# A change to a kernel

A Trainium2 kernel in raw Bass. Each change is traced through the code before it is run; then its result is given, and at the end why.

## The inputs

From the reference program:

~~~python
kernel_name = 'mk_gnn_preln_d4_gnn_r8_953ea3'
~~~

The reference program's inputs, by name, type and shape:

~~~text
x: float32 [12500, 16]
src: int32 [400000]
dst: int32 [400000]
edge_attr_8: float32 [400000, 8]
node_vec1: float32 [12500, 1]
L0_gnn_W1: float32 [16, 96]
L0_gnn_a_src1: float32 [3, 32]
L0_gnn_a_dst1: float32 [3, 32]
L0_gnn_b1: float32 [96]
L0_gnn_W2: float32 [96, 32]
L0_gnn_a_src2: float32 [1, 32]
L0_gnn_a_dst2: float32 [1, 32]
L0_gnn_b2: float32 [32]
L0_gnn_Wf: float32 [32, 16]
L0_gnn_bf: float32 [16]
L1_gnn_W1: float32 [64, 32]
L1_gnn_b1: float32 [64]
L1_gnn_W2: float32 [16, 64]
L1_gnn_b2: float32 [16]
L2_gnn_W_msg_tp: float32 [16, 8, 16]
L2_gnn_W_msg_lin: float32 [16, 16]
L2_gnn_W_upd_tp: float32 [16, 16, 16]
L2_gnn_W_upd_lin: float32 [16, 16]
L3_gnn_pre_w1: float32 [16, 256]
L3_gnn_pre_b1: float32 [256]
L3_gnn_pre_w2: float32 [256, 256]
L3_gnn_pre_b2: float32 [256]
L3_gnn_conv_w: float32 [256, 256]
L3_gnn_conv_b: float32 [256]
L3_gnn_post_w1: float32 [512, 256]
L3_gnn_post_b1: float32 [256]
L3_gnn_post_w2: float32 [256, 16]
L3_gnn_post_b2: float32 [16]
~~~

## The kernel

This version passes the check below. Parts that the changes do not touch are left out, as marked.

~~~python
from contextlib import ExitStack
import concourse.bass as bass
from concourse import mybir
# ... lines 4 to 9 stand in the diff
ds = bass.ds
P = 128
N = 12500
E = 400000
D = 16
EP = E // P
NT = -(-N // P)
NP = NT * P
CH = 125
NCH = EP // CH
SUB = 25
FULL = N // NT
REST = N - FULL * NT
BIG = 1e30
HID = 256
ACCS = 5
MT2 = 40
# ... lines 27 to 32 stand in the diff
    return ap.to_broadcast(shape)
class Chain:
    def __init__(self, eng, sem, base=0):
        self.eng, self.sem, self.base, self.n = eng, sem, base, 0
    def __call__(self, ins):
        ins.then_inc(self.sem, 1)
        self.n += 1
        self.eng.wait_ge(self.sem, self.base + self.n)
def chunks(eng, count, peel, body, ring=2, tail=0):
    assert (count - peel - tail) % ring == 0
    for k in range(peel):
        body(k, k % ring)
    with eng.Fori(0, (count - peel - tail) // ring) as i:
        for j in range(ring):
            body(i * ring + (peel + j), (peel + j) % ring)
    for k in range(count - tail, count):
        body(k, k % ring)
def held(eng, *values):
    return [v if isinstance(v, int) else eng.snap(v) for v in values]
def first(k, n):
    return isinstance(k, int) and k < n
class Kernel:
# ... lines 55 to 58 left out
    def sb(self, name, shape, dt=F32, ctx=None):
        self.uid += 1
        return (ctx or self.ctx).enter_context(self.nc.sbuf_tensor(f"{name}_{self.uid}", shape, dt))
    def ps(self, name, shape, ctx):
        self.uid += 1
        return ctx.enter_context(self.nc.psum_tensor(f"{name}_{self.uid}", shape, F32))
    def sem(self, name, ctx):
        self.uid += 1
        s = ctx.enter_context(self.nc.semaphore(f"{name}_{self.uid}"))
        if s.num in self.sem_seen:
            self.sem_old.append(s)
        self.sem_seen.add(s.num)
        return s
# ... lines 72 to 80 left out
    def dram(self, name, shape, dt=F32):
        return self.nc.dram_tensor(name, shape, dt, kind="Internal").ap()
    def setup(self):
        nc, t = self.nc, self.t
        sb = self.sb
# ... lines 86 to 92 stand in the diff
        self.end_i = sb("end_i", [P, NT], I32)
        self.start_i = sb("start_i", [P, NT], I32)
# ... lines 95 to 101 left out
        self.tail = sb("last_rows", [P, HID])
        self.counts = sb("counts", [P, NT])
        self.order_w = sb("order_weights", [P, 3])
# ... lines 105 to 110 stand in the diff
        self.acc_pe = self.dram("acc_matmul", (NP, D))
        self.acc = [self.dram(f"acc{i}", (NP + P, D)) for i in range(ACCS)]
        with ExitStack() as c:
# ... lines 114 to 121 left out
            s_in, s_dve, s_pool, s_pe = (self.sem(x, c) for x in ("loaded", "dve_done", "pool_done", "pe_done"))
            s_z, s_x, s_samp, s_prep = (self.sem(x, c) for x in ("zeroed", "x_loaded", "samples_written", "prepared"))
# ... lines 124 to 129 stand in the diff
                def _(sp):
                    sp.dma_start(dsti[:], t["dst"].rearrange("(p c) -> p c", p=P)).then_inc(s_in, 16)
                    sp.dma_start(self.sidx[:], t["src"].rearrange("(p c) -> p c", p=P)).then_inc(s_in, 16)
                    sp.wait_ge(s_dve, 2)
# ... lines 134 to 152 left out
                def _(v):
                    v.memset(self.X[:], 0.0).then_inc(s_dve, 1)
                    v.memset(zer[:], 0.0).then_inc(s_dve, 1)
                    v.wait_ge(s_in, 32)
# ... lines 157 to 163 stand in the diff
                    v.wait_ge(s_pool, 5)
# ... lines 165 to 170 stand in the diff
                    pe.wait_ge(s_dve, 3)
                    pe.matmul(pq[:, 0:P], bcast(dstf[:, 0:1], [P, P]), self.ident[:], start=True, stop=True)
                    pe.matmul(pq[:, P:2 * P], bcast(dstf[:, EP - 1:EP], [P, P]), self.ident[:], start=True, stop=True).then_inc(s_pe, 1)
# ... lines 174 to 177 left out
            part = sb("part", [P, NT + 1], F32, c)
# ... lines 179 to 185 left out
            pos = sb("pos", [P, NT], F32, c)
# ... lines 187 to 192 stand in the diff
            wm, wb = sb("column_masks", [P, 3], F32, c), sb("powers", [P, 4], F32, c)
            wi = sb("power_bits", [P, 2], I32, c)
            with self.block() as block:
# ... lines 196 to 275 left out
                def _(pe):
# ... lines 277 to 294 stand in the diff
                    for s in range(3):
# ... lines 296 to 337 left out
    def linear(self, X, K, W, M, Y, bias=None, add=False):
        nc = self.nc
        C, GT = {16: (7, 14), 32: (2, 14), 48: (2, 2)}.get(K, (1, 7))
        groups, turns = NT // GT, GT // C
        KC, MC = C * K, C * M
# ... lines 343 to 417 left out
    def table(self, T, width, tab, starts=None, col=0, w=0):
# ... lines 419 to 435 left out
    def fixup(self, rows, W, tail, heads=0):
# ... lines 437 to 445 left out
            M = sb("maxima", [P, 1 + P])
            T = sb("scratch", [P, P])
            U = sb("scratch2", [P, P])
            neg = sb("neg", [P, P])
# ... lines 450 to 537 left out
    def node_rows(self, rows, R, Y):
        nc = self.nc
        with ExitStack() as c:
            s_g = self.dsem("node_rows")
            with self.block() as block:
                @block.gpsimd
                def _(g):
                    for i in range(NT):
# ... lines 546 to 570 stand in the diff
            s_st = [sem(f"starts_in{b}") for b in range(2)]
            s_g = [self.dsem(f"gathered{b}") for b in range(2)]
            s_o = [sem(f"rows_out{b}") for b in range(2)]
            s_used, s_v, s_e, s_x, s_done, s_pass = (sem(x) for x in (
# ... lines 575 to 579 left out
            HG, HR, HC = 5, 4, 60
# ... lines 581 to 587 left out
            OL = [sb(f"low_onehot{b}", [P, HG, P], BF16) for b in range(HR)]
            OH = [sb(f"high_onehot{b}", [P, HG, NT], BF16) for b in range(HR)]
# ... lines 590 to 625 stand in the diff
                        w(v.tensor_copy(lowf, low))
                        w(v.tensor_scalar(low, idx, 7, None, ALU.logical_shift_right))
                        w(v.tensor_copy(highf, low))
                    def onehots(ob, a):
                        v.tensor_tensor(OL[ob][:], bcast(io[:].unsqueeze(1), [P, HG, P]),
                                        bcast(LOf[:, a:a + HG].unsqueeze(2), [P, HG, P]), ALU.is_equal)
                        v.tensor_tensor(OH[ob][:], bcast(io[:, 0:NT].unsqueeze(1), [P, HG, NT]),
                                        bcast(HIf[:, a:a + HG].unsqueeze(2), [P, HG, NT]), ALU.is_equal).then_inc(s_oh, 1)
                    if part == 0:
                        each = lambda t: t[:].rearrange("p (k c) -> p k c", c=HG)
                        src_bits(w0, self.sidx[:].rearrange("p (k c) -> p k c", c=CH)[:, :, 2 * HC:CH], each(LO), each(LOf), each(HIf))
                        for q in range(EARLY):
# ... lines 638 to 654 stand in the diff
                        w(v.tensor_copy(ST[0][:, 0, :], D0[:, ad_col:ad_col + heads]) if first(k, 1) else
                          v.tensor_copy(M[:, :, 0:1], last_m[:].unsqueeze(2)))
                        for h in range(heads):
# ... lines 658 to 664 stand in the diff
                        if first(k, 1):
                            v.tensor_copy(M[:, :, 0:1], last_m[:].unsqueeze(2))
                        for h in range(heads):
                            ins = v.tensor_tensor_scan(M[:, h, 1:1 + CH], ng, EE[:, h, :], last_m[:, h:h + 1], ALU.add, ALU.max)
# ... lines 669 to 720 stand in the diff
                    @block.vector
# ... lines 722 to 728 stand in the diff
                    @block.vector
                    def _(v):
                        v.tensor_tensor(self.counts[:], self.counts[:], hp[:, 0:NT], ALU.add).then_inc(s1, 1)
                        v.wait_ge(s2, 1)
                        v.tensor_copy(cT[0:NT, :], hp[0:NT, P:2 * P]).then_inc(s1, 1)
# ... lines 734 to 738 left out
                    def _(sp):
                        sp.wait_ge(s1, 2)
                        sp.dma_start(hd.rearrange("(a b) -> a b", b=P), cT[0:NT, :]).then_inc(s3, 16)
                        sp.wait_ge(s3, 16)
# ... lines 743 to 748 stand in the diff
# ... lines 749 to 753 left out
            x = sb("exps", [P, 2, NT, heads])
# ... lines 755 to 800 left out
    def layer0(self):
        nc, t = self.nc, self.t
        F2 = 32
        with ExitStack() as c:
# ... lines 805 to 844 left out
            S1 = sb("S1", [P, NT, 3 * D])
            with ExitStack() as c2:
# ... lines 847 to 850 left out
                with self.block() as block:
                    @block.vector
                    def _(v):
                        v.tensor_copy(T1[:, :, 0:3], Y[:, :, 0:3])
# ... lines 855 to 861 stand in the diff
            S2 = S1[:].rearrange("p t f -> p (t f)")[:, 0:NT * F2].rearrange("p (t f) -> p t f", f=F2)
            with ExitStack() as c2:
                T2 = self.sb("T2", [P, NT, F2 + 2], F32, c2)
                with ExitStack() as c3:
                    Y1 = self.sb("Y1", [P, NT, 96], F32, c3)
                    self.linear(S1, 3 * D, W1b[:], 96, Y1, bias=b1[:])
# ... lines 868 to 874 stand in the diff
                @block.vector
                def _(v):
                    v.tensor_tensor(S2, S2, bcast(b2[:].unsqueeze(1), [P, NT, F2]), ALU.add).then_inc(s_b, 1)
# ... lines 878 to 885 left out
        sb, sem = (lambda n, s, d=F32: self.sb(n, s, d, c)), (lambda n: self.sem(n, c))
# ... lines 887 to 893 left out
        o.s_eq, o.s_sum, o.s_sv, o.s_ixs, o.s_chunk, o.s_pass, o.s_sp = (sem(x) for x in (
            "equality_ready", "sums_ready", "sums_copied", "sum_rows_ready", "chunk_added", "pool_passed", "rows_passed"))
# ... lines 896 to 901 left out
        at, used = held(sp, k * CH + j * o.width * ACCS, k * o.sums + self.row_groups(o, j - 2))
# ... lines 903 to 905 left out
        src = self.src_rows.rearrange("(o c) p -> o c p", o=1)[:, ds(at, n * ACCS), :]
# ... lines 907 to 916 left out
        j, at = g // o.width, g % o.width * ACCS
# ... lines 918 to 924 left out
    def tile_buffers(self, c, o, mt, onehot, lanes=2):
        sb, sem = (lambda n, s, d=F32: self.sb(n, s, d, c)), (lambda n: self.sem(n, c))
        o.mt, o.OW, o.ring, o.lanes = mt, onehot, len(onehot), lanes
        o.LOI = sb("src_bits", [P, mt], I32)
        o.LO = [sb(f"src_row{b}", [P, mt]) for b in range(2)]
        o.H8 = sb("src_lane", [P, mt])
# ... lines 931 to 941 left out
    def src_bits(self, v, w, o, src, b):
        w(v.tensor_copy(o.LOI[:], src))
        w(v.tensor_scalar(o.LOI[:], o.LOI[:], 7, None, ALU.bitwise_and))
        w(v.tensor_copy(o.H8[:], o.LOI[:]))
        w(v.tensor_copy(o.LOI[:], src))
        w(v.tensor_scalar(o.LOI[:], o.LOI[:], 3, None, ALU.logical_shift_right))
        w(v.tensor_copy(o.LO[b][:], o.LOI[:]))
    def lanes(self, v, w, o):
        w(v.tensor_tensor(o.E8[:], bcast(self.iota_f[:, 0:8].unsqueeze(1), [P, o.mt, 8]),
                          bcast(o.H8[:].unsqueeze(2), [P, o.mt, 8]), ALU.is_equal))
# ... lines 952 to 981 left out
        for part in range(PARTS):
# ... lines 983 to 1038 left out
    def sum_accumulators(self, A, parts, clear, rows=None, Y=None):
# ... lines 1040 to 1154 left out
    def sheaf_edges(self, rows, W1z, W2b, b1, b2):
# ... lines 1156 to 1159 left out
        with ExitStack() as c:
# ... lines 1161 to 1169 left out
            Q = sb("products", [P, CH, 2 * D])
# ... lines 1171 to 1213 left out
            with self.block() as block:
                @block.sync
                def _(sp):
                    def load(k, b):
                        at, before, last = held(sp, k * CH, k - 1, k * 1)
                        if not first(k, 2):
                            sp.wait_ge(s_used, before)
                        sp.dma_start(IX[b][:], srcv[:, ds(at, CH)]).then_inc(s_ix[b], 16)
                        if not first(k, 1):
                            sp.wait_ge(s_stu, last)
                        sp.dma_start(ST[:], stv[:, ds(at, CH), :]).then_inc(s_st, 16)
                    def step(k, b):
                        for j in range(o.loads):
                            if j == 2 and not (isinstance(k, int) and k == NCH - 1):
                                load(k + 1, 1 - b)
                            self.rows_in(sp, o, k, b, j)
# ... lines 1230 to 1352 left out
                def _(v):
# ... lines 1354 to 1361 left out
                    def compute(k, b):
# ... lines 1363 to 1373 left out
                        for f in range(D):
                            ins = v.tensor_tensor_scan(XY[:, 0:CH, D + f], sm, ST[:, :, 1 + f], DL[1 - b][:, f:f + 1], ALU.mult, ALU.add)
# ... lines 1376 to 1382 stand in the diff
                        self.src_bits(v, w, o, srcc[:, SC:CH], b)
                        w(v.tensor_scalar(o.LN[b][:], o.LO[b][:], -1.0, None, ALU.mult))
                        v.sem_inc(o.s_lo, 1)
# ... lines 1386 to 1459 left out
    def layer2(self):
# ... lines 1461 to 1463 left out
        with ExitStack() as c:
# ... lines 1465 to 1491 left out
            with ExitStack() as c2:
                A = self.sb("src_sums", [P, NT, D], F32, c2)
                B = self.sb("messages", [P, NT, D], F32, c2)
                OP = self.sb("outer", [P, NT, P], F32, c2)
                U = self.sb("update", [P, NT, D], F32, c2)
# ... lines 1497 to 1521 left out
    def message_edges(self, Wm, NE_):
        nc = self.nc
        W = D + 1
        norm = (D * NE_) ** -0.5
        with ExitStack() as c:
# ... lines 1527 to 1532 stand in the diff
            D0 = sb("first_dst_rows", [P, W])
# ... lines 1534 to 1547 left out
            s_in = [sem(f"inputs_in{b}") for b in range(2)]
            s_used, s_v, s_pm, s_t, s_pt, s_m, s_ms = (sem(x) for x in (
                "inputs_used", "dve_chain", "outer_ready", "transposed", "transposed_copied", "message_ready", "message_copied"))
            s_d0 = self.dsem("first_dst_in")
            GR, GS = -(-CH // 4), o.sums
# ... lines 1553 to 1558 stand in the diff
                def _(sp):
                    def load(k, b, used):
                        at, before = held(sp, k * CH, used)
                        if not first(k, 2):
                            sp.wait_ge(s_used, before)
# ... lines 1564 to 1569 stand in the diff
                                load(k + 1, 1 - b, k * 1)
                            self.rows_in(sp, o, k, b, j)
# ... lines 1572 to 1607 left out
                    def products(k, b):
                        for s in range(GR + 1):
                            if s < GR:
                                transposes(k, b, s)
                            if s >= 1:
                                second(k, b, s - 1)
                            for g in range(GS):
                                if need[g] + 2 == s:
                                    sums(k, g)
                            if s >= 1 and not first(k, 1):
                                for i in tiles[s - 1]:
                                    self.tile_sum(pe, o, k - 1, 1 - b, i)
# ... lines 1620 to 1640 left out
                    def step(k, b):
                        for s in range(GR + 1):
                            if s < GR:
                                n = min(4, CH - 4 * s)
                                r = (b + s) % 2
                                a.wait_ge(s_t, k * GR + (s + 1))
                                if not first(k, 1) or s >= 2:
                                    a.wait_ge(s_m, k * GR + (s - 1))
                                nc.scalar.activation(PT[r][:, 0:n * P], tp[r][:, 0:n * P], ACT.Copy).then_inc(s_pt, 1)
                            if s >= 1:
                                silu(k, s - 1)
                            for g in range(GS):
                                if need[g] + 2 == s:
                                    sums_out(k, b, g)
                            if s < GR and not first(k, 1):
                                if s == 0:
                                    a.wait_ge(o.s_lo, k * 1)
                                for i in tiles[s]:
                                    self.onehot_act(a, o, k - 1, 1 - b, i)
# ... lines 1660 to 1664 left out
                def _(v):
                    w0 = Chain(v, s_v)
# ... lines 1667 to 1669 left out
# ... lines 1670 to 1683 stand in the diff
                        for f in range(D):
                            ins = v.tensor_tensor_scan(XF[b][:, :, f], sm, ST[b][:, :, 1 + f], XF[1 - b][:, CH - 1, f:f + 1], ALU.mult, ALU.add)
# ... lines 1686 to 1781 left out
            s_sp = sem("sp_passed")
# ... lines 1783 to 1883 left out
        RING = 4
        count = EP // SUB
# ... lines 1886 to 1902 left out
                    def load(k, b):
                        at, stored, done = held(sp, k * SUB, turn(k, b, 32) - 32, k - (RING - 2))
                        if not first(k, RING):
                            sp.wait_ge(s_o[b], stored)
                            sp.sem_inc(s_sp, 1)
                            sp.wait_ge(s_done, done)
                            sp.sem_inc(s_sp, 1)
                        sp.dma_start(IX[b][:], srcv[:, ds(at, SUB)]).then_inc(s_ix[b], 16)
# ... lines 1911 to 1966 left out
            s_sp = sem("sp_passed")
# ... lines 1968 to 1974 left out
                    def load(g, i):
                        at, used = held(sp, g * 1, g - 1)
                        if not first(g, 2):
                            sp.wait_ge(s_1, used)
                            sp.sem_inc(s_sp, 1)
                        sp.dma_start(HD[i][:].rearrange("p m n -> p (m n)").unsqueeze(1), hidv[:, ds(at, 1), :]).then_inc(s_hd[i], 16)
# ... lines 1981 to 2087 left out
~~~

## The check

Each version is built for the chip and then run in the instruction-level simulator with its race detector on. The run must end, and the outputs must be finite and agree with the reference within bounds. A version can fail by a data race, a semaphore race, a deadlock, NaN or inf, wrong values, a read of memory that it has not written, or a refusal by the build. The simulator fills memory that was never written with NaN and refuses most reads of bytes that still belong to an earlier tile.

## Change 1, to the kernel above

~~~diff
--- before.py
+++ after.py
@@ -4,6 +4,7 @@
 F32 = mybir.dt.float32
 I32 = mybir.dt.int32
 BF16 = mybir.dt.bfloat16
+F16 = mybir.dt.float16
 ALU = mybir.AluOpType
 ACT = mybir.ActivationFunctionType
 AX = mybir.AxisListType
@@ -27,6 +28,8 @@
 MT = 55
 PARTS = 3
 Q8 = NP // 8
+CODES = -(-Q8 // P)
+BLK = 4
 EQC = CH - MT2
 assert EP * P == E and NCH * CH == EP and EQC % ACCS == 0 and MT >= MT2 and (CH - MT) % ACCS == 0
 def bcast(ap, shape):
@@ -86,7 +89,6 @@
         self.ident = sb("ident", [P, P])
         self.lower = sb("lower", [P, P])
         self.same = sb("same", [P, EP])
-        self.srcf = sb("srcf", [P, EP])
         self.sidx = sb("sidx", [P, EP], I32)
         self.X = sb("X", [P, NT, D])
         self.H = sb("H", [P, NT, D])
@@ -105,6 +107,7 @@
         self.order_t = sb("order_tests", [P, 3])
         self.iota_f = sb("iota_f", [P, P])
         self.src_rows = self.dram("src_rows", (EP, P))
+        self.code_rows = self.dram("src_code_rows", (EP, 2 * P), F16)
         self.starts3 = self.dram("starts3", (E + NP, 3))
         self.starts1 = self.dram("starts1", (E + NP, 1))
         self.starts17 = self.dram("starts17", (E + NP, D + 1))
@@ -124,6 +127,8 @@
             pq = self.ps("bc", [P, 512], c)
             NB = EP // SUB
             samp = sb("samp", [P, NB], F32, c)
+            bits = sb("src_bits", [P, EP], I32, c)
+            srcf, codef, lanef = (sb(n, [P, EP], F32, c) for n in ("srcf", "src_code", "src_lane"))
             samples = self.dram("samples", (P, NB))
             with self.block() as block:
                 @block.sync
@@ -157,7 +162,7 @@
                     v.tensor_copy(dstf[:], dsti[:]).then_inc(s_dve, 1)
                     v.wait_ge(s_dve, 3)
                     v.tensor_copy(samp[:], dstf[:, 0:EP:SUB]).then_inc(s_dve, 1)
-                    v.tensor_copy(self.srcf[:], self.sidx[:])
+                    v.tensor_copy(srcf[:], self.sidx[:])
                     v.tensor_copy(self.dst0_i[:], dsti[:, 0:1])
                     v.memset(self.same[:, 0:1], 0.0)
                     v.tensor_tensor(self.same[:, 1:EP], dstf[:, 1:EP], dstf[:, 0:EP - 1], ALU.is_equal)
@@ -165,6 +170,13 @@
                     v.tensor_copy(self.iota_f[:], ifi[:])
                     v.tensor_copy(io[:], ioi[:])
                     v.tensor_copy(pf[:], pi[:]).then_inc(s_dve, 1)
+                    v.tensor_scalar(bits[:], self.sidx[:], 3, None, ALU.logical_shift_right).then_inc(s_dve, 1)
+                    v.wait_ge(s_dve, 6)
+                    v.tensor_copy(codef[:], bits[:]).then_inc(s_dve, 1)
+                    v.wait_ge(s_dve, 7)
+                    v.tensor_scalar(bits[:], self.sidx[:], 7, None, ALU.bitwise_and).then_inc(s_dve, 1)
+                    v.wait_ge(s_dve, 8)
+                    v.tensor_copy(lanef[:], bits[:]).then_inc(s_dve, 1)
                 @block.tensor
                 def _(pe):
                     pe.wait_ge(s_pool, 7)
@@ -187,6 +199,7 @@
             s_v, s_i, s_g2u = (self.sem(x, c) for x in ("dve_chain", "indices", "samples_used"))
             s_g2, s_g3 = self.dsem("samples_in"), self.dsem("edges_in")
             turned = [sb(f"src_turned{i}", [P, P], F32, c) for i in range(2)]
+            turned16 = [sb(f"src_code_turned{i}", [P, 2, P], F16, c) for i in range(2)]
             tps = [self.ps(f"src_turned_ps{i}", [P, 512], c) for i in range(2)]
             s_tp, s_tc = self.sem("src_turned", c), self.sem("src_turned_copied", c)
             s_to = [self.sem(f"src_rows_out{i}", c) for i in range(2)]
@@ -277,18 +290,24 @@
                     for k in range(NCH):
                         if k >= 2:
                             pe.wait_ge(s_tc, k - 1)
-                        pe.transpose(tps[k % 2][0:CH, 0:P], self.srcf[:, k * CH:(k + 1) * CH], self.ident[:]).then_inc(s_tp, 1)
+                        for i, values in enumerate((srcf, codef, lanef)):
+                            last = pe.transpose(tps[k % 2][0:CH, i * P:(i + 1) * P], values[:, k * CH:(k + 1) * CH], self.ident[:])
+                        last.then_inc(s_tp, 1)
                 @block.scalar
                 def _(a):
                     for k in range(NCH):
                         a.wait_ge(s_tp, k + 1)
                         if k >= 2:
-                            a.wait_ge(s_to[k % 2], 16 * (k // 2))
-                        nc.scalar.activation(turned[k % 2][0:CH, :], tps[k % 2][0:CH, 0:P], ACT.Copy).then_inc(s_tc, 1)
+                            a.wait_ge(s_to[k % 2], 32 * (k // 2))
+                        nc.scalar.activation(turned[k % 2][0:CH, :], tps[k % 2][0:CH, 0:P], ACT.Copy)
+                        nc.scalar.activation(turned16[k % 2][0:CH, :, :], tps[k % 2][0:CH, P:3 * P].rearrange("p (a b) -> p a b", b=P),
+                                             ACT.Copy).then_inc(s_tc, 1)
                         a.wait_ge(s_tc, k + 1)
                         a.dma_start(self.src_rows[k * CH:(k + 1) * CH, :], turned[k % 2][0:CH, :]).then_inc(s_to[k % 2], 16)
+                        a.dma_start(self.code_rows[k * CH:(k + 1) * CH, :],
+                                    turned16[k % 2][0:CH, :, :].rearrange("p a b -> p (a b)")).then_inc(s_to[k % 2], 16)
                     for i in range(2):
-                        a.wait_ge(s_to[i], 16 * ((NCH + 1 - i) // 2))
+                        a.wait_ge(s_to[i], 32 * ((NCH + 1 - i) // 2))
                 @block.gpsimd
                 def _(g):
                     g.wait_ge(s_i, 1)
@@ -546,25 +565,41 @@
                         g.indirect_dma_start(Y[:, i, :], None, rows, bass.IndirectOffsetOnAxis(
                             ap=self.end_i[:, i:i + 1], axis=0)).then_inc(s_g, 16)
                     g.wait_ge(s_g, 16 * NT)
-    def gat_edges(self, tab, WT, heads, F, starts, rows, ad_col, part):
+    def gat_edges(self, tab, WT, heads, F, starts, rows, ad_col, part, spare, load_alpha):
         nc = self.nc
         W = heads * (F + 1)
         R = W + heads
+        HF = heads + F
+        PX = (36, 20)[part]
+        PC = CH - PX
+        NB = PX // BLK
+        HALVES = 8 * F // P
+        LPH = 8 // HALVES
+        RING = (3, 2)[part]
+        FH = 16
+        units = heads * F // FH
+        assert NB * BLK == PX and (2 * NB) % RING == 0
         with ExitStack() as c:
             sb, sem = (lambda n, s, d=F32: self.sb(n, s, d, c)), (lambda n: self.sem(n, c))
-            by_head = lambda t, n: t[:, 0:heads * n].rearrange("p (h c) -> p h c", h=heads)
-            neg = sb("neg", [P, EP])
+            by_head = lambda t, n: t.rearrange("p (h c) -> p h c", h=heads)
+            neg = [sb(f"neg{b}", [P, CH]) for b in range(2)]
             IX = [sb(f"src_index{b}", [P, CH], I32) for b in range(2)]
             G = [sb(f"gathered{b}", [P, CH, WT]) for b in range(2)]
             ST = [sb(f"start_values{b}", [P, CH, heads]) for b in range(2)]
-            AD = by_head(self.ps("alpha_dst", [P, 512], c), CH)
+            if heads > 1:
+                banks = [self.ps(n, [P, 512], c) for n in ("alpha_dst", "maxima", "weights")]
+                at = [0, 0, 0]
+            else:
+                banks = [self.ps("alpha_dst_maxima_weights", [P, 512], c)] * 3
+                at = [0, CH, 2 * CH + 1]
+            AD = by_head(banks[0][:, at[0]:at[0] + heads * CH], CH)
             EE = sb("scores", [P, heads, CH])
-            M = by_head(self.ps("maxima", [P, 512], c), 1 + CH)
-            XP = by_head(self.ps("weights", [P, 512], c), CH)
+            M = by_head(banks[1][:, at[1]:at[1] + heads * (1 + CH)], 1 + CH)
+            XP = by_head(banks[2][:, at[2]:at[2] + heads * CH], CH)
             XD = sb("decays", [P, heads, CH])
             last_ad = sb("last_alpha_dst", [P, heads])
             last_m = sb("last_maxima", [P, heads])
-            PR = sb("products", [P, F, CH])
+            PR = sb("products", [P, FH, CH])
             OUT = [sb(f"scanned{b}", [P, CH, R]) for b in range(2)]
             D0 = sb("first_dst_rows", [P, WT])
             s_ix = [sem(f"index_in{b}") for b in range(2)]
@@ -590,36 +625,96 @@
             hp = self.ps("histogram", [P, 512], c)
             s_io, s_oh, s_ohu = (sem(x) for x in ("iota", "onehots_ready", "onehots_used"))
             assert NT * P >= N and NT <= P and GROUPS % HR == 0 and 2 * HC + HG == CH
+            TB = sb("table_parts", [P, PARTS, CODES, 8 * F], BF16)
+            spare_at = CODES * BLK * P // 2
+            CO = [spare[:, 0:spare_at].bitcast(BF16).rearrange("p (t e) -> p t e", e=BLK * P),
+                  sb("code_onehot1", [P, CODES, BLK * P], BF16)[:]]
+            MK = [spare[:, spare_at + i * BLK * P:spare_at + (i + 1) * BLK * P] for i in range(2)]
+            MK += [sb(f"masked{i}", [P, BLK * P])[:] for i in range(2, 2 * HALVES)]
+            TF = OUT[0][:].rearrange("p c r -> p (c r)")[:, 0:CODES * 8 * F].rearrange("p (t x) -> p t x", t=CODES)
+            CR = [sb(f"code_rows{i}", [P, BLK, 2, P], F16) for i in range(RING)]
+            cid, cidi = sb("code_of", [P, CODES]), sb("code_of_int", [P, CODES], I32)
+            hid, hidi = sb("lane_of", [P, HALVES]), sb("lane_of_int", [P, 1], I32)
+            WS = sb("select_weights", [F, HF])
+            SEL = sb("select", [P, HF])
+            REP = spare[0:F, spare_at + 2 * BLK * P:spare_at + 2 * BLK * P + P]
+            gp = [self.ps(f"lanes_ps{i}", [P, 512], c) for i in range(2 * HALVES)]
+            gq = self.ps("picked_ps", [P, 512], c)
+            (s_tz, s_tf, s_tb, s_al, s_se, s_sel, s_og, s_gp, s_mk, s_gq, s_gc, s_sp) = (sem(x) for x in (
+                "table_cleared", "table_in", "table_split", "alpha_in", "select_weights_ready", "select_ready",
+                "codes_ready", "lanes_ready", "masked_ready", "picked_ready", "picked_copied", "sp_passed"))
+            s_cr = [sem(f"code_rows_in{i}") for i in range(RING)]
+            crow = self.code_rows.rearrange("(o c) x -> o c x", o=1)
             with self.block() as block:
                 @block.sync
                 def _(sp):
+                    sp.wait_ge(s_tz, 1)
+                    feat = tab[:, heads:HF]
+                    for t_ in range(CODES):
+                        m = min(P, Q8 - t_ * P)
+                        sp.dma_start(TF[0:m, t_, :].rearrange("p (h f) -> p h f", f=F),
+                                     feat[t_ * 8 * P:(t_ * P + m) * 8, :].rearrange("(p h) f -> p h f", h=8)).then_inc(s_tf, 16)
+                    load_alpha(sp, WS, s_al)
                     def load(k, b):
                         at, used = held(sp, k * CH, k - 1)
                         if not first(k, 2):
                             sp.wait_ge(s_used, used)
+                            sp.sem_inc(s_sp, 1)
                         sp.dma_start(IX[b][:], srcv[:, ds(at, CH)]).then_inc(s_ix[b], 16)
                         sp.dma_start(ST[b][:], stv[:, ds(at, CH), :]).then_inc(s_st[b], 16)
-                    chunks(sp, NCH, 3, load)
+                    def codes(k, b, q):
+                        i = ((1 - b) * NB + q) % RING
+                        at, picked = held(sp, k * CH + PC + q * BLK, (k - 1) * NB + (q - RING + 1))
+                        if not first(k, 2) or q >= RING:
+                            sp.wait_ge(s_mk, picked)
+                            sp.sem_inc(s_sp, 1)
+                        sp.dma_start(CR[i][:].rearrange("p c a e -> p c (a e)"),
+                                     bcast(crow[:, ds(at, BLK), :], [P, BLK, 2 * P])).then_inc(s_cr[i], 16)
+                    def step(k, b):
+                        if not (isinstance(k, int) and k == NCH - 1):
+                            load(k + 1, 1 - b)
+                            for q in range(NB):
+                                codes(k + 1, 1 - b, q)
+                    load(0, 0)
+                    chunks(sp, NCH, 2, step, tail=1)
                 @block.gpsimd
                 def _(g):
                     g.iota(ioi[:], pattern=[[1, P]], base=0, channel_multiplier=0).then_inc(s_io, 1)
+                    g.iota(cidi[:], pattern=[[P, CODES]], base=0, channel_multiplier=1).then_inc(s_io, 1)
+                    g.iota(hidi[:], pattern=[[0, 1]], base=0, channel_multiplier=1).then_inc(s_io, 1)
                     g.indirect_dma_start(D0[:], None, tab, bass.IndirectOffsetOnAxis(ap=self.dst0_i[:], axis=0)).then_inc(s_d0, 16)
                     def gather(k, b):
                         g.wait_ge(s_ix[b], (k - b) * 8 + 16)
                         g.sem_inc(s_pass, 1)
-                        for j in range(CH):
+                        for j in range(CH if first(k, 1) else PC):
                             g.indirect_dma_start(G[b][:, j, :], None, tab, bass.IndirectOffsetOnAxis(
                                 ap=IX[b][:, j:j + 1], axis=0)).then_inc(s_g[b], 16)
                     chunks(g, NCH, 3, gather)
                 @block.vector
                 def _(v):
                     w0 = Chain(v, s_v)
-                    v.tensor_scalar(neg[:], self.same[:], 1.0, BIG, ALU.subtract, ALU.mult)
+                    v.memset(TF[:, CODES - 1, :], 0.0).then_inc(s_tz, 1)
                     v.memset(last_ad[:], 0.0)
                     v.memset(last_m[:], -BIG)
                     w0(v.memset(OUT[1][:], 0.0))
-                    v.wait_ge(s_io, 1)
+                    v.wait_ge(s_io, 3)
                     w0(v.tensor_copy(io[:], ioi[:]))
+                    w0(v.tensor_copy(cid[:], cidi[:]))
+                    w0(v.tensor_scalar(hidi[:], hidi[:], F.bit_length() - 1, None, ALU.logical_shift_right))
+                    w0(v.tensor_copy(hid[:, 0:1], hidi[:]))
+                    if HALVES > 1:
+                        w0(v.tensor_scalar(hid[:, 1:2], hid[:, 0:1], float(LPH), None, ALU.add))
+                    v.tensor_copy(REP.rearrange("p (a f) -> p a f", f=F), bcast(self.ident[0:F, 0:F].unsqueeze(1), [F, P // F, F]))
+                    v.wait_ge(s_al, 16)
+                    v.tensor_copy(WS[:, heads:HF], self.ident[0:F, 0:F]).then_inc(s_se, 1)
+                    v.wait_ge(s_sel, 1)
+                    w0(v.tensor_copy(SEL[:], gq[:, 0:HF]))
+                    v.wait_ge(s_tf, 16 * CODES)
+                    for i in range(PARTS):
+                        w0(v.tensor_copy(TB[:, i], TF))
+                        if i < PARTS - 1:
+                            w0(v.tensor_tensor(TF, TF, TB[:, i], ALU.subtract))
+                    v.sem_inc(s_tb, 1)
                     K = [0]
                     def src_bits(w, idx, low, lowf, highf):
                         w(v.tensor_scalar(low, idx, P - 1, None, ALU.bitwise_and))
@@ -638,17 +733,37 @@
                             if q >= HR:
                                 v.wait_ge(s_ohu, q - HR + 1)
                             onehots(q % HR, q * HG)
-                    def count_src(k, w):
-                        src_bits(w, self.sidx[:, ds(k * CH + part * HC, HC)], LO[:, 0:HC], LOf[:, 0:HC], HIf[:, 0:HC])
-                        for q in range(GROUPS):
+                    def lanes(k, b, s):
+                        if isinstance(k, int) and k == NCH - 1:
+                            return
+                        if s >= 2:
+                            n, q = b * NB + s - 2, s - 2
+                            v.wait_ge(s_gp, k * NB + (q + 1))
+                            lane = CR[n % RING][:, :, 1, :]
+                            for h in range(HALVES):
+                                ins = v.scalar_tensor_tensor(MK[(n % 2) * HALVES + h].rearrange("p (c e) -> p c e", e=P), lane, hid[:, h:h + 1],
+                                                             gp[(n % 2) * HALVES + h][:].rearrange("p (c e) -> p c e", e=P), ALU.is_equal, ALU.mult)
+                            ins.then_inc(s_mk, 1)
+                        if s < NB:
+                            n = b * NB + s
+                            v.wait_ge(s_cr[n % RING], self.ring_loads(k, b, s, NB, RING))
+                            if s < 2 and not first(k, 1):
+                                v.wait_ge(s_gp, k * NB + (s - 1))
+                            code = CR[n % RING][:, :, 0, :]
+                            for t_ in range(CODES):
+                                ins = v.tensor_scalar(CO[n % 2][:, t_, :].rearrange("p (c e) -> p c e", e=P), code, cid[:, t_:t_ + 1], None, ALU.is_equal)
+                            ins.then_inc(s_og, 1)
+                    def count_src(k, q0, q1):
+                        for q in range(q0, q1):
                             if not first(k, 1) or q >= HR or EARLY:
                                 v.wait_ge(s_ohu, k * GROUPS + (EARLY + q - HR + 1))
                             onehots((EARLY + q) % HR, q * HG)
                     def compute(k, b):
                         w = Chain(v, s_v, w0.n + k * K[0] if not first(k, 1) else w0.n)
-                        sm, ng = self.same[:, ds(k * CH, CH)], neg[:, ds(k * CH, CH)]
+                        sm, ng = self.same[:, ds(k * CH, CH)], neg[b][:]
                         m = k * 8 + 16 - 8 * b if not isinstance(k, int) else 16 * (k // 2 + 1)
-                        count_src(k, w)
+                        w(v.tensor_scalar(ng, sm, 1.0, BIG, ALU.subtract, ALU.mult))
+                        src_bits(w, self.sidx[:, ds(k * CH + part * HC, HC)], LO[:, 0:HC], LOf[:, 0:HC], HIf[:, 0:HC])
                         v.wait_ge(s_st[b], m)
                         if first(k, 1):
                             v.wait_ge(s_d0, 16)
@@ -658,7 +773,11 @@
                             ins = v.tensor_tensor_scan(AD[:, h, :], sm, ST[b][:, :, h], last_ad[:, h:h + 1], ALU.mult, ALU.add)
                         w(ins)
                         w(v.tensor_copy(last_ad[:].unsqueeze(2), AD[:, :, CH - 1:CH]))
-                        v.wait_ge(s_g[b], m * CH)
+                        lanes(k, b, 0)
+                        lanes(k, b, 1)
+                        v.wait_ge(s_g[b], m * PC + (16 * PX if b == 0 else 0))
+                        if not first(k, 1):
+                            v.wait_ge(s_gc, k * NB)
                         w(v.tensor_tensor(EE[:], AD, G[b][:, :, 0:heads].rearrange("p c h -> p h c"), ALU.add))
                         w(v.tensor_scalar(XP, EE[:], 0.2, None, ALU.mult))
                         w(v.tensor_tensor(EE[:], EE[:], XP, ALU.max))
@@ -669,52 +788,112 @@
                         w(ins)
                         w(v.tensor_tensor(XD[:], M[:, :, 0:CH], bcast(ng.unsqueeze(1), [P, heads, CH]), ALU.add))
                         v.tensor_tensor(XD[:], XD[:], M[:, :, 1:1 + CH], ALU.subtract)
-                        v.tensor_tensor(XP, EE[:], M[:, :, 1:1 + CH], ALU.subtract).then_inc(s_e, 1)
                         v.tensor_copy(last_m[:].unsqueeze(2), M[:, :, CH:CH + 1])
                         if not first(k, 2):
                             v.wait_ge(s_o[b], m - 16)
                         w(v.tensor_copy(OUT[b][:, :, W:R], M[:, :, 1:1 + CH].rearrange("p h c -> p c h")))
+                        v.tensor_tensor(XP, EE[:], M[:, :, 1:1 + CH], ALU.subtract).then_inc(s_e, 1)
+                        lanes(k, b, 2)
                         v.wait_ge(s_x, k + 1)
-                        for h in range(heads):
-                            w(v.tensor_tensor(PR[:], G[b][:, :, heads:heads + F].rearrange("p c f -> p f c"),
-                                              bcast(XP[:, h, :].unsqueeze(1), [P, F, CH]), ALU.mult))
-                            for f in range(F + 1):
+                        for u in range(units):
+                            h, f0 = u * FH // F, u * FH % F
+                            w(v.tensor_tensor(PR[:], G[b][:, :, heads + f0:heads + f0 + FH].rearrange("p c f -> p f c"),
+                                              bcast(XP[:, h, :].unsqueeze(1), [P, FH, CH]), ALU.mult))
+                            for f in range(0 if f0 == 0 else f0 + 1, f0 + FH + 1):
                                 col = h * (F + 1) + f
-                                ins = v.tensor_tensor_scan(OUT[b][:, :, col], XD[:, h, :], XP[:, h, :] if f == 0 else PR[:, f - 1, :],
+                                ins = v.tensor_tensor_scan(OUT[b][:, :, col], XD[:, h, :], XP[:, h, :] if f == 0 else PR[:, f - 1 - f0, :],
                                                            OUT[1 - b][:, CH - 1, col:col + 1], ALU.mult, ALU.add)
-                            if h < heads - 1:
+                                if f == f0 + FH // 2:
+                                    lanes(k, b, 3 + 2 * u)
+                            if u < units - 1:
                                 w(ins)
+                                lanes(k, b, 4 + 2 * u)
                         ins.then_inc(s_done, 1)
                         v.sem_inc(s_used, 1)
                         v.wait_ge(s_done, k + 1)
+                        seen = 2 + 2 * units
+                        lanes(k, b, seen)
+                        left = NB + 1 - seen
+                        for i in range(left + 1):
+                            count_src(k, GROUPS * i // (left + 1), GROUPS * (i + 1) // (left + 1))
+                            if i < left:
+                                lanes(k, b, seen + 1 + i)
                         if first(k, 1):
                             K[0] = w.n
                         assert w.n == K[0]
-                    chunks(v, NCH, 3, compute)
+                    chunks(v, NCH, 2, compute, tail=1)
                     v.tensor_copy(self.tail[:, 0:R], OUT[(NCH - 1) % 2][:, CH - 1, :])
                 @block.scalar
                 def _(a):
+                    def copies(k, b, q0, q1):
+                        for q in range(q0, q1):
+                            a.wait_ge(s_gq, k * NB + (q + 1))
+                            if q == 0 and not first(k, 1):
+                                a.wait_ge(s_used, k * 1)
+                            nc.scalar.activation(G[1 - b][:, PC + q * BLK:PC + (q + 1) * BLK, 0:HF],
+                                                 gq[:, 0:BLK * HF].rearrange("p (c f) -> p c f", f=HF), ACT.Copy).then_inc(s_gc, 1)
                     def exps(k, b):
                         at = k * CH if isinstance(k, int) else a.snap(k * CH)
+                        more = not (isinstance(k, int) and k == NCH - 1)
                         a.wait_ge(s_e, k + 1)
                         nc.scalar.activation(XD[:], XD[:], ACT.Exp)
                         nc.scalar.activation(XP, XP, ACT.Exp).then_inc(s_x, 1)
+                        early = min(2 * units - 1, NB)
+                        if more:
+                            copies(k, b, 0, early)
                         a.wait_ge(s_done, k + 1)
                         a.dma_start(outv[:, ds(at, CH), :], OUT[b][:]).then_inc(s_o[b], 16)
-                    chunks(a, NCH, 3, exps)
+                        if more:
+                            copies(k, b, early, NB)
+                    chunks(a, NCH, 2, exps, tail=1)
                     for b in range(2):
                         a.wait_ge(s_o[b], 16 * ((NCH + 1 - b) // 2))
                 @block.tensor
                 def _(pe):
+                    pe.wait_ge(s_se, 1)
+                    pe.matmul(gq[:, 0:HF], REP, WS[:], start=True, stop=True).then_inc(s_sel, 1)
                     def count(n, ob, opening):
                         pe.wait_ge(s_oh, n + 1)
                         for j in range(HG):
                             last = pe.matmul(hp[:, 0:NT], OL[ob][:, j, :], OH[ob][:, j, :],
                                              start=opening and j == 0, stop=False, skip_group_check=True)
                         last.then_inc(s_ohu, 1)
+                    def pick(k, b, s):
+                        if isinstance(k, int) and k == NCH - 1:
+                            return
+                        if s >= 2:
+                            n, q = b * NB + s - 2, s - 2
+                            pe.wait_ge(s_mk, k * NB + (q + 1))
+                            if not first(k, 1) or q >= 1:
+                                pe.wait_ge(s_gc, k * NB + q)
+                            for j in range(BLK):
+                                for h in range(HALVES):
+                                    last = pe.matmul(gq[:, j * HF:(j + 1) * HF], MK[(n % 2) * HALVES + h][:, j * P:(j + 1) * P], SEL[:],
+                                                     start=h == 0, stop=h == HALVES - 1)
+                            last.then_inc(s_gq, 1)
+                        if s < NB:
+                            n = b * NB + s
+                            pe.wait_ge(s_og, k * NB + (s + 1))
+                            for h in range(HALVES):
+                                for t_ in range(CODES):
+                                    for i in range(PARTS):
+                                        last = pe.matmul(gp[(n % 2) * HALVES + h][:], TB[:, i, t_, h * P:(h + 1) * P], CO[n % 2][:, t_, :],
+                                                         start=t_ == 0 and i == 0, stop=t_ == CODES - 1 and i == PARTS - 1)
+                            last.then_inc(s_gp, 1)
                     for q in range(EARLY):
                         count(q, q % HR, q == 0)
-                    chunks(pe, NCH * GROUPS, HR, lambda n, ob: count(n + EARLY, (ob + EARLY) % HR, EARLY == 0 and first(n, 1)), HR)
+                    pe.wait_ge(s_tb, 1)
+                    def products(k, b):
+                        seen = 2 + 2 * units
+                        for s in range(seen + 1):
+                            pick(k, b, s)
+                        left = NB + 1 - seen
+                        for i in range(left + 1):
+                            for q in range(GROUPS * i // (left + 1), GROUPS * (i + 1) // (left + 1)):
+                                count(k * GROUPS + (q + EARLY), (EARLY + q) % HR, EARLY == 0 and first(k, 1) and q == 0)
+                            if i < left:
+                                pick(k, b, seen + 1 + i)
+                    chunks(pe, NCH, 2, products, tail=1)
             if part == 0:
                 s1 = sem("counts_kept")
                 with self.block() as block:
@@ -722,7 +901,7 @@
                     def _(v):
                         v.tensor_copy(self.counts[:], hp[:, 0:NT]).then_inc(s1, 1)
             else:
-                cT = sb("counts_T", [P, P])
+                cT = PR[:].rearrange("p f c -> p (f c)")[:, 0:P]
                 hd = self.dram("src_degree", (NP,))
                 s1, s2, s3, s4 = (sem(x) for x in ("counts_ready", "counts_turned", "counts_out", "counts_in"))
                 with self.block() as block:
@@ -743,6 +922,11 @@
                         sp.dma_start(self.deg_s[:], hd.rearrange("(p t) -> p t", p=P)).then_inc(s4, 16)
                         sp.wait_ge(s4, 16)
         self.fixup(rows, W, self.tail, heads)
+    def ring_loads(self, k, b, q, per, ring):
+        if isinstance(k, int):
+            return 16 * ((k * per + q) // ring + 1)
+        turns = 8 * (2 * per // ring)
+        return k * turns + (16 * ((b * per + q) // ring + 1) - b * turns)
     def gat_nodes(self, TN, heads, F, ad_col, rows, S):
         nc = self.nc
         W = heads * (F + 1)
@@ -855,7 +1039,9 @@
                         v.tensor_copy(T1[:, :, 3:3 + D], self.H[:])
                         v.tensor_copy(T1[:, :, 3 + D:6 + D], Y[:, :, 3:6]).then_inc(s_c, 1)
                 self.table(T1, 6 + D, tab1, self.starts3, 3 + D, 3)
-                self.gat_edges(tab1, 6 + D, 3, D, self.starts3, rows1, 3 + D, 0)
+                def load_alpha1(sp, WS, s_al):
+                    sp.dma_start(WS[:, 0:3], W1x[:, 0:3]).then_inc(s_al, 16)
+                self.gat_edges(tab1, 6 + D, 3, D, self.starts3, rows1, 3 + D, 0, S1[:].rearrange("p t f -> p (t f)"), load_alpha1)
                 self.gat_nodes(T1, 3, D, 3 + D, rows1, S1)
             rows2 = self.dram("gat2_rows", (E + 1, F2 + 2))
             tab2 = self.dram("gat2_table", (NP, F2 + 2))
@@ -868,7 +1054,10 @@
                     self.selu(Y1[:], 96)
                     self.linear(Y1, 96, W2x[:], F2 + 2, T2)
                 self.table(T2, F2 + 2, tab2, self.starts1, F2 + 1, 1)
-                self.gat_edges(tab2, F2 + 2, 1, F2, self.starts1, rows2, F2 + 1, 1)
+                def load_alpha2(sp, WS, s_al):
+                    with nc.allow_non_contiguous_dma(reason="a small vector, a value per partition"):
+                        sp.dma_start(WS[:, 0:1], t["L0_gnn_a_src2"].rearrange("h c -> c h")).then_inc(s_al, 16)
+                self.gat_edges(tab2, F2 + 2, 1, F2, self.starts1, rows2, F2 + 1, 1, S1[:].rearrange("p t f -> p (t f)"), load_alpha2)
                 self.gat_nodes(T2, 1, F2, F2 + 1, rows2, S2)
             s_b = self.sem("biased", c)
             with self.block() as block:
@@ -1376,7 +1565,7 @@
                         w(ins)
                         v.tensor_copy(DL[b][:], XY[:, CH - 1, D:2 * D]).then_inc(s_stu, 1)
                         v.wait_ge(s_g[b], m * CH)
-                        v.tensor_copy(srcc[:], self.srcf[:, ds(k * CH, CH)])
+                        v.tensor_copy(srcc[:], IX[b][:])
                         v.tensor_copy(XY[:, 0:CH, 0:D], G[b][:, :, 1:W]).then_inc(s_xy, 1)
                         w(v.tensor_copy(SN[:], G[b][:, :, 0]))
                         v.sem_inc(s_used, 1)
@@ -1527,6 +1716,7 @@
             sb, sem = (lambda n, s, d=F32: self.sb(n, s, d, c)), (lambda n: self.sem(n, c))
             ST = [sb(f"start_values{b}", [P, CH, W]) for b in range(2)]
             EA = [sb(f"edge_attr{b}", [P, CH, NE_]) for b in range(2)]
+            IX = [sb(f"src_index{b}", [P, CH], I32) for b in range(2)]
             XF = [sb(f"dst_features{b}", [P, CH, D]) for b in range(2)]
             PM = [sb(f"outer{b}", [P, 4, D, NE_]) for b in range(2)]
             PT = [sb(f"outerT{b}", [P, 512]) for b in range(2)]
@@ -1553,6 +1743,7 @@
             need = [(ACCS * g + ACCS - 1) // 4 for g in range(GS)]
             tiles = [range(q * MT2 // GR, (q + 1) * MT2 // GR) for q in range(GR)]
             stv = self.starts17[0:E, :].rearrange("(p c) w -> p c w", p=P)
+            srcv = self.t["src"].rearrange("(p c) -> p c", p=P)
             eav = self.t["edge_attr_8"].rearrange("(p c) w -> p c w", p=P)
             with self.block() as block:
                 @block.sync
@@ -1564,6 +1755,7 @@
                             sp.sem_inc(o.s_sp, 1)
                         sp.dma_start(ST[b][:], stv[:, ds(at, CH), :]).then_inc(s_in[b], 16)
                         sp.dma_start(EA[b][:], eav[:, ds(at, CH), :]).then_inc(s_in[b], 16)
+                        sp.dma_start(IX[b][:], srcv[:, ds(at, CH)]).then_inc(s_in[b], 16)
                     def step(k, b):
                         for j in range(o.loads):
                             if j == 2 and not (isinstance(k, int) and k == NCH - 1):
@@ -1670,14 +1862,14 @@
                     def compute(k, b):
                         w = Chain(v, s_v, w0.n + k * K[0] if not first(k, 1) else w0.n)
                         sm = self.same[:, ds(k * CH, CH)]
-                        m = k * 16 + 32 - 16 * b if not isinstance(k, int) else 32 * (k // 2 + 1)
+                        m = k * 24 + 48 - 24 * b if not isinstance(k, int) else 48 * (k // 2 + 1)
                         v.wait_ge(s_in[b], m)
                         if first(k, 1):
                             v.wait_ge(s_d0, 16)
                             w(v.tensor_copy(ST[b][:, 0, :], D0[:]))
-                            v.tensor_copy(srcc[:], self.srcf[:, ds(k * CH, CH)])
+                            v.tensor_copy(srcc[:], IX[b][:])
                         else:
-                            w(v.tensor_copy(srcc[:], self.srcf[:, ds(k * CH, CH)]))
+                            w(v.tensor_copy(srcc[:], IX[b][:]))
                         if not first(k, 2):
                             v.wait_ge(o.s_chunk, k - 1)
                         v.tensor_copy(o.IXS[b][:], self.sidx[:, ds(k * CH, CH)]).then_inc(o.s_ixs, 1)
~~~

### Trace

1. The hunks in order.
 - Constants: `CODES = 13` (Q8 = 1568) and `BLK = 4`.
 - Setup: `self.srcf` becomes local `srcf`, with new `codef`, `lanef`, `bits` and DRAM `code_rows` in F16. Three transposes go into each `tps` bank, with two ACT copies and two DMAs on `s_to`.
 - `gat_edges`: per-chunk `neg`, shared PSUM banks when heads is 1, and 16-wide `PR`. The last PX columns of chunk k+1 come from one-hot matmuls (`TB`, `CO`, `gp`, `MK`, `SEL`, `gq`), copied into `G[1-b]` by ACT. The histogram is interleaved with this, and `cT` aliases `PR`.
 - `ring_loads`, the two callers with `spare` and `load_alpha`, then `IX[b]` in place of `srcf` in the sheaf and message kernels.

2. Setup, DVE counts. `s_dve` increments are X 1, zer 2, dstf 3, samp 4, pf 5. `bits` makes 6, codef 7, the second `bits` 8. The waits 6, 7, 8 match, and the second write of `bits` waits for codef's read. The closing copy into lanef is read in the later block.

3. Setup, turning. Three 128-column fp32 outputs take 384 of 512 columns in one bank; each transpose is complete in itself. PE at k waits `s_tc >= k-1`, which the second ACT copy posts, after both reads of that bank. `s_to` now gains 32 per use: k=2 waits 32, k=24 waits 384, and the ends wait 32*13 and 32*12. Codes reach 1567, below 2048, so F16 is exact.

4. Shapes. Part 0: heads 3, F 16, PX 36, PC 89, NB 9, RING 3, HALVES 1, units 3. Part 1: heads 1, F 32, PX 20, PC 105, NB 5, RING 2, HALVES 2, units 2. `TF` takes 1664 of 6750 and 3328 of 4250 floats of OUT[0]. Spare has 98*48 = 4704 floats: CO[0] 3328, MK to 4352, REP to 4480. These are disjoint.

5. PSUM. Part 0 shows 3 + hp 1 + gp 2 + gq 1 = 7 banks; part 1 shows 1 + 1 + 4 + 1 = 7. Does the shared bank of part 1 (376 columns) collide between DVE and ACT? The Trainium skill's PSUM page says two engines in one bank and quadrant collide even at different columns. The XP subtraction with `s_e` now comes after the `last_m` and OUT copies that read M. Between `s_e` and `s_x`, DVE runs only `lanes(k, b, 2)`, on gp banks and SBUF. ACT later reads only gq. That ordering separates them.

6. Is the arithmetic right? Node = 8*code + lane; `TF` rows come in blocks of 128 codes, the last having m = 32 rows over a memset-zero tile (`s_tz` orders memset before DMA). Three bf16 parts carry the fp32 value. `hid` is p>>4, or p>>5 and that plus 4. REP.T @ WS gives each (lane, f) row the alpha weight and the identity, so `gq` yields alpha then features, the table's own first HF columns. The stt takes one PSUM input. Padded table rows enter the products with zero weight, so they must be finite; the writer `table` is left out, but `tab` has NP rows.

7. Prologue ordering. DVE waits `s_al`, writes WS, posts `s_se`; PE posts `s_sel`; DVE copies SEL. TF waits 16*13 on `s_tf`. PE waits `s_tb` before picks. PE does SEL before EARLY counts and DVE posts `s_se` before EARLY one-hots, so no cycle is there.

8. Code ring. For chunk k+1, `i = ((1-b)*NB + q) % RING` equals the consumer's `n % RING`. Phase 0: q=0..2 free, q=3 waits `s_mk >= 1`. Phase 1, q=0: picked = 9-2 = 7, the mask of index 6. `ring_loads`, part 0, k=2, q=0: 2*48+16 = 112 = 16*(18//3+1). k=3: 144+64-48 = 160 = 16*(27//3+1). Part 1 has turns 40; k=3: 120+16*(5//2+1)-40 = 128 = 16*(15//2+1). One load per slot is outstanding.

9. WAR on CO, gp, MK, gq. `lanes` s>=2 waits `s_gp` of q=s-2 before rewriting the same-parity CO; s<2 at k>=1 waits kNB+s-1, index g-2. PE rewrites gp after waiting `s_mk` of s-2. Could MK be rewritten while PE reads it? The `s_gp` for q is posted in `pick(q)` after the selecting matmuls of q-2, and the TensorE page says matmuls complete in program order. gq waits `s_gc >= k*NB+q`. All ordered.

10. Trip counts. Part 0 lanes run 0,1,2, then 3,4,5,6,7, then 8, then 9,10: last mask q=8. Part 1 runs 0,1,2,3,4,5,6: last q=4. In part 1, u=1 scans f=17..32, `PR` index 0..15, lane step at f=24. PE's order is the same, with counts at 0,4,8,12 in part 0. No `w` call sits in `lanes` or `count_src`, so K stays constant.

11. Deadlock. ACT makes 5 early copies (part 0) before `s_done`; q=4 needs `pick(6)`, which needs `lanes(6)`, issued before the last unit. `lanes(7)` needs gp index 5, hence gq q=3, hence `s_gc` 3, among the early ones. Part 1: 3 early copies need `lanes(4)`, and `lanes(5)` needs `s_gc` 1. Remaining copies follow `s_done` and feed `pick(8)`, `pick(9)`, `pick(10)` in part 0 and `pick(6)` in part 1. DVE at k+1 waits `s_gc >= (k+1)*NB`, all suppliable. SP's `load(k+1)` waits chunk k-1 only. No cycle.

12. G slots. Gather total for b=0 is 16*125+16*89*(k/2) = m*PC+16*PX; b=1 is m*PC. ACT waits `s_used >= k` before writing G[1-b]. `sem_inc(s_used)` may outrun the last scan, but the last G read is the PR product, already waited by `w`. Gather and ACT columns are disjoint; columns beyond HF are not read by the printed lines.

13. Histogram. `src_bits` now precedes later one-hots of the same chunk; LOf is rewritten only in the next chunk, behind that chunk's waited `w` on `ng`, which comes after them and covers their reads. Ring slots agree since GROUPS = 12 is divisible by 4. `cT` uses PR after the block.

14. Sheaf: `IX[b]` is loaded before the gather that `s_g` covers, and `s_used` follows a waited later op. Message: three DMAs make 48 per pair; k=2 gives 96, k=3 gives 96, as 24k+48-24b. Other `s_in` waiters, if any, are in left-out lines.

15. Space. Part 1 adds TB 19968, CO 13312, MK 4096, CR 4096 and frees neg 11500, PR 8000, srcf 12500: about +9.5 KB. The full total cannot be formed; the large visible buffers come to roughly 196 KB, below the 208 KiB of the SBUF page.

16. No fault is found. The riskiest access is ACT's write into `G[1-b]` beside the gather, closed by `a.wait_ge(s_used, k * 1)` and DVE's `v.wait_ge(s_gc, k * NB)`. Residual doubt lies in space and in padded table rows. The forecast is a pass.

Verdict before the run: it passes the check (chance of passing: 77 in 100).

### Result

The version passed the check. It also gave the right result on a Trainium2 chip.

## Why change 1 passed

A near version failed with a data race:

~~~text
PsumBankConflict: PSUM bank conflict (core 0): Activation READ(alpha_dst_maxima_weights_276) and the earlier DVE READ(alpha_dst_maxima_weights_276) both use PSUM bank 0, partitions 0-31, and nothing orders them: the earlier instruction is DVE instruction #5858 and engine Activation is only synchronized with DVE instructions through #5857.
Prior Instruction I-10944 : DVE TensorCopy out=[dt.float32@last_maxima_280_set:[[1, 128], [1, 1]]] in=[dt.float32@alpha_dst_maxima_weights_276_set+250:[[512, 128], [1, 1]]] 
[cut]
~~~

From that version to this one:

~~~diff
--- before.py
+++ after.py
@@ -789,10 +789,10 @@
                         w(v.tensor_tensor(XD[:], M[:, :, 0:CH], bcast(ng.unsqueeze(1), [P, heads, CH]), ALU.add))
                         v.tensor_tensor(XD[:], XD[:], M[:, :, 1:1 + CH], ALU.subtract)
-                        v.tensor_tensor(XP, EE[:], M[:, :, 1:1 + CH], ALU.subtract).then_inc(s_e, 1)
                         v.tensor_copy(last_m[:].unsqueeze(2), M[:, :, CH:CH + 1])
-                        lanes(k, b, 2)
                         if not first(k, 2):
                             v.wait_ge(s_o[b], m - 16)
                         w(v.tensor_copy(OUT[b][:, :, W:R], M[:, :, 1:1 + CH].rearrange("p h c -> p c h")))
+                        v.tensor_tensor(XP, EE[:], M[:, :, 1:1 + CH], ALU.subtract).then_inc(s_e, 1)
+                        lanes(k, b, 2)
                         v.wait_ge(s_x, k + 1)
                         for u in range(units):
~~~

The fragile place is the single PSUM bank that holds AD, M and XP when `heads` is 1. There the XP exponent on ScalarE must not overlap any VectorE access to the bank. In this version `v.tensor_copy(last_m[:]...)` and the waited OUT copy, which read M, come before the XP subtraction that carries `.then_inc(s_e, 1)`. ScalarE starts its exponents only after `a.wait_ge(s_e, k + 1)`, and VectorE touches the bank again only after `v.wait_ge(s_x, k + 1)`. Between the two, VectorE runs `lanes(k, b, 2)`, which uses gp banks and SBUF.

The near version posted `s_e` before both copies that read M. Its message names the DVE TensorCopy into `last_maxima`, which reads the bank at column +250, the last M column (125 + 125), as DVE #5858, with Activation synchronized through #5857. The OUT copy, issued later still, likely raced as well.

The deciding rule is the PSUM page's: two engines in one bank and quadrant collide even at different columns and even when both read. The message applies it to partitions 0-31. By that page the near version would risk a collision error and wrong reads on a chip; no chip run of it is shown. Part 0 gives the three tensors separate banks, so it does not share this risk.

The trace in hindsight. The forecast was right, and step 5 decided it: it named the shared bank, the rule and the new place of the `s_e` post. Step 16 ranked the ScalarE write into `G[1-b]` as riskier, but the near run shows the shared bank was the place that broke.

Step 3 is false in "Codes reach 1567": with sources below N = 12500 the largest code is 12499 >> 3 = 1562; 1567 is the last code of the padded table. Its F16 conclusion stands.

Recounts of the ring, gather, lane and semaphore numbers agree. Step 15's "roughly 196 KB" was a guess without summands. Steps 6 and 14 rested on left-out lines. The result settles the space, the finite padded rows and the unseen `s_in` waiters for this run.

To carry over. When several PSUM tensors are merged into one bank, check that every access by the signalling engine to any of them comes no later than the compute instruction that carries the semaphore post, or after the wait for the other engine's answer, reads at other columns included.
